# A change to a kernel

A Trainium2 kernel in raw Bass. Each change is traced through the code before it is run; then its result is given, and at the end why.

## The inputs

From the reference program:

~~~python
kernel_name = 'mk_perceiver_d1_seqx_r8_7a944b'
~~~

The reference program's inputs, by name, type and shape:

~~~text
x: float32 [4, 128, 128]
ctx_1024: float32 [4, 2048, 128]
mask_BxS2_bk0: bool [4, 2048]
L0_xattn_g1: float32 [128]
L0_xattn_b1: float32 [128]
L0_xattn_g2: float32 [128]
L0_xattn_b2: float32 [128]
L0_xattn_Wq: float32 [128, 1024]
L0_xattn_Wkv: float32 [128, 2048]
L0_xattn_Wout: float32 [1024, 128]
L0_attn_Wq: float32 [128, 128]
L0_attn_bq: float32 [128]
L0_attn_Wk: float32 [128, 128]
L0_attn_bk: float32 [128]
L0_attn_Wv: float32 [128, 128]
L0_attn_bv: float32 [128]
L0_attn_Wo: float32 [128, 128]
L0_attn_bo: float32 [128]
L0_ffn_router_weight: float32 [128, 8]
L0_ffn_w1: float32 [8, 128, 352]
L0_ffn_w2: float32 [8, 176, 128]
~~~

## The kernel

This version passes the check below. Parts that the changes do not touch are left out, as marked.

~~~python
from contextlib import ExitStack
import concourse.bass as bass
from concourse import mybir
ALU = mybir.AluOpType
ACT = mybir.ActivationFunctionType
AX_X = mybir.AxisListType.X
F32 = mybir.dt.float32
F16 = mybir.dt.float16
BF16 = mybir.dt.bfloat16
I32 = mybir.dt.int32
U8 = mybir.dt.uint8
EPS = 1e-5
MASKED = -1e30
OUTSIDE = -3e9
WINDOW = 32
def perceiver_block(nc, x, ctxt, mask, g1, b1, g2, b2, Wq, Wkv, Wout,
                    aWq, abq, aWk, abk, aWv, abv, aWo, abo, rw, w1, w2, out):
    B, L, D = x.shape
    S = ctxt.shape[1]
    INNER = Wq.shape[1]
    DH = 64
    H = INNER // DH
    NC = S // 128
    NP = NC // 2
    NJ = INNER // 128
    HG = H // 2
    GC = HG * L
    QB = H * L
    E, _, F2 = w1.shape
    F = F2 // 2
    FH = F // 2
    AH = 16
    DK = D // AH
    ASCALE = DK ** -0.5
    XSCALE = 1.0 / 8.0
    SHIFT = 4.0
    TSCALE = 2.0 ** -5
    BL = B * L
    with ExitStack() as ctx:
        def sb(name, shape, dt):
            return ctx.enter_context(nc.sbuf_tensor(name, shape, dt))
        def sem(name):
            return ctx.enter_context(nc.semaphore(name))
        ps = ctx.enter_context(nc.psum_tensor("ps", [128, 8, 512], F32))
# ... lines 45 to 47 left out
        fold = sb("fold", [128, 128], F32)
        gt = sb("gt", [128, 2, 128], F32)
        gb = sb("gb", [128, 4], F32)
# ... lines 51 to 83 left out
        reg = sb("reg", [128, 9216], F32)
        wq_s = reg[:, 0:1024]
        wkv_s = reg[:, 1024:3072]
# ... lines 87 to 94 left out
        th = reg[:, 2048:3072].bitcast(F16).rearrange("p (t n) -> p t n", t=2)
        tl = reg[:, 3072:4096].bitcast(F16).rearrange("p (t n) -> p t n", t=2)
        on = reg[:, 4096:4608].rearrange("p (h d) -> p h d", h=HG)
        oT = reg[:, 4608:5632].rearrange("p (j n) -> p j n", j=NJ)
        rT = reg[0:64, 5632:5696].bitcast(F16)
        mbias = reg[:, 6000:6000 + B * NC]
        mt = reg[:, 5696:5696 + (NP + 1) * H].rearrange("p (u h) -> p u h", h=H)
        rinv = sb("rinv", [128, HG], F32)
        wv = sb("wv", [128, 2, 2, H, DH + 1], F16)
        wo_s = sb("wo_s", [128, NJ, D], F32)
        c32 = reg[:, 6100:6100 + B * 2 * H].rearrange("p (b t h) -> p b t h", b=B, t=2)
        mall = sb("mall", [128, H], F32)
        r32 = sb("r32", [128, 2, H], F32)
        rhl = sb("rhl", [128, 2, 2, H], F16)
# ... lines 109 to 150 left out
            r_log r_exp f_y f_t f_g f_o f_acc out_sent ready_out pre""".split()
        s = {n: sem(n) for n in names}
        mask_rows = mask.rearrange("b (c k) -> (b c) k", c=NP)
        x_rows = x.rearrange("b l d -> l b d")
        out_rows = out.rearrange("b l d -> l b d")
        ctx_rows = ctxt.rearrange("b (p c k) d -> b p k c d", p=NP, c=2)
        T_WK, T_WQ, T_WV, T_LT, T_QT, T_QQ = 0, 4, 5, 7, 8, 16
        N_FILL = T_QQ + H
        block = ctx.enter_context(nc.Block())
        def counts(eng):
            n = eng.value_load(pack[0:1, 0:1], min_val=0, max_val=2 ** 24)
            off = eng.value_load(pack[0:1, 1:2], min_val=0, max_val=2 ** 24)
            return (lambda b: nc.s_assert_within(eng.snap((n >> (b * 6)) & 63), 2, NC, skip_runtime_bounds_check_because="clamped when packed"),
                    lambda b: nc.s_assert_within(eng.snap((off >> (b * 6)) & 63), 0, 3 * NC, skip_runtime_bounds_check_because="clamped when packed"),
                    lambda b: nc.s_assert_within(eng.snap((n >> (b * 6 + 1)) & 31), 1, NP, skip_runtime_bounds_check_because="clamped when packed"),
                    lambda b: nc.s_assert_within(eng.snap((off >> (b * 6 + 1)) & 31), 0, 3 * NP, skip_runtime_bounds_check_because="clamped when packed"))
        def prepared(e, part):
            src = ps[:, 2 * (e % 4):2 * (e % 4) + 2, :]
            flat = src.rearrange("p k n -> p (k n)")
            if e < T_WQ:
                return wk2[part][:, 4 * e:4 * e + 4, :, :].rearrange("p h t a -> p (h t a)"), flat
            if e < T_WV:
                return wqt[:, part, :], flat
            if e < T_LT:
                return wv[:, part, e - T_WV, :, 0:DH], src.rearrange("p k (h d) -> p (k h) d", h=8)
            if e < T_QT:
                return zlT[:].rearrange("p a b l -> p (a b l)"), src[:, 0, :].bitcast(F16)
            if e < T_QQ:
                k = 2 * (e - T_QT)
                rows = slice(64 * part, 128)
                return q2[rows, k:k + 2, :].rearrange("p h n -> p (h n)"), flat[rows]
            h = e - T_QQ
            return (qq[:, part, :, :, h * 128:h * 128 + 128],
                    src.rearrange("p t (b l) -> p t b l", b=B))
        @block.sync
        def _(sp):
            sp.dma_start(mk[:], mask_rows).then_inc(s["mask_in"], 16)
            sp.dma_start(wkv_s[:, 0:INNER], Wkv[:, 0:INNER]).then_inc(s["wk_in"], 16)
            sp.dma_start(xs[:], x_rows).then_inc(s["x_in"], 16)
            sp.dma_start(wq_s, Wq).then_inc(s["wq_in"], 16)
            sp.dma_start(wkv_s[:, INNER:], Wkv[:, INNER:]).then_inc(s["wv_in"], 16)
            sp.dma_start(wo_s[:], Wout.rearrange("(j p) d -> p j d", p=128)).then_inc(s["wo_in"], 16)
            sp.wait_ge(s["meta_done"], 1)
            _, _, pairs, _ = counts(sp)
            with sp.Fori(0, B // 2) as pair:
                for par in range(2):
                    b = 2 * pair + par
                    n = pairs(b)
                    sp.wait_ge(s["slab_free"], b + 1)
                    sp.sem_inc(s["passed_sp"], 1)
                    with sp.Fori(0, n) as i:
                        sp.dma_start(raw_pairs[:, par, bass.ds(i, 1), :, :].rearrange("p o c d -> p (o c) d"),
                                     ctx_rows[bass.ds(b, 1), bass.ds(NP - 1 - i, 1), :, :, :]
                                     .rearrange("a o k c d -> (a o k) c d")).then_inc(s[f"ctx_in{par}"], 16)
            sp.wait_ge(s["slab_free"], B + 2)
            sp.dma_start(w1_s, w1.rearrange("e h f -> h e f")).then_inc(s["late_in"], 16)
            sp.wait_ge(s["c_done"], 1)
            sp.dma_start(w2_s, w2.rearrange("e (c f) d -> f (e c) d", c=2)).then_inc(s["late_in"], 16)
            sp.dma_start(rw_s, rw).then_inc(s["late_in"], 16)
            for k, w in enumerate((aWq, aWk, aWv, aWo)):
                sp.dma_start(aw[:, k, :], w).then_inc(s["late_in"], 16)
            for k, v in enumerate((abq, abk)):
                sp.dma_start(ab[:, k:k + 1], v.rearrange("(p o) -> p o", o=1)).then_inc(s["late_in"], 16)
            for k, v in enumerate((abv, abo)):
                sp.dma_start(abr[:, k, :], v.rearrange("(o d) -> o d", o=1).broadcast_to([128, 128])
                             ).then_inc(s["late_in"], 16)
            sp.wait_ge(s["ready_out"], 1)
            sp.dma_start(out_rows, xs[:]).then_inc(s["out_sent"], 16)
            sp.wait_ge(s["out_sent"], 16)
        LATE = 16 * 11
        @block.gpsimd
        def _(pool):
            order = [0]
            def link(ins):
                order[0] += 1
                ins.then_inc(s["const_done"], 1)
                pool.wait_ge(s["const_done"], order[0])
            for k, v in enumerate((g2, b2)):
                pool.dma_start(gb[:, k + 2:k + 3], v.rearrange("(p o) -> p o", o=1)).then_inc(s["gb2_in"], 16)
            link(pool.memset(ident[:], 0.0))
            link(pool.affine_select(out=ident[:], in_=ident[:], compare_op=ALU.not_equal, fill=1.0,
                                    base=0, pattern=[[-1, 128]], channel_multiplier=1))
            link(pool.iota(weight[:].rearrange("p (b c) -> p b c", b=B), [[0, B], [-2, NP]], base=NC,
                           channel_multiplier=0, allow_small_or_imprecise_dtypes=True))
            link(pool.affine_select(out=fold[:], in_=ident[:], compare_op=ALU.not_equal, fill=-1.0,
# ... lines 236 to 266 left out
            with pool.Fori(0, B // 2) as half:
                for par in range(2):
# ... lines 269 to 292 left out
                    with pool.Fori(0, n) as i:
# ... lines 294 to 306 left out
                        pool.wait_ge(s["z_hi"], u + 1)
                        pool.tensor_tensor(lo, rows, hi, ALU.subtract).then_inc(s["z_ready"], 1)
                    pool.wait_ge(s["z_ready"], off + n)
                    pool.sem_inc(s["slab_free"], 1)
            for k in range(2):
# ... lines 312 to 320 left out
        N_CONST = 6 + 5 + 12 + 2
        @block.tensor
        def _(pe):
            def half(e, k):
                return ps[:, 2 * (e % 4) + k, :]
            pe.wait_ge(s["const_done"], 5)
            pe.wait_ge(s["fl_done"], 3)
            pe.matmul(ps[0:1, 6, 0:B * NP], flag[:], ident[0:B * NP, 0:B * NP], start=True, stop=True)
            for c in range(2):
                mm = pe.transpose(ps[:, 7, c * B * NP:(c + 1) * B * NP], mkf[:, c * 128:c * 128 + 128],
                                  ident[0:B * NP, 0:B * NP])
            mm.then_inc(s["cnt_done"], 1)
            pe.wait_ge(s["gt_done"], 1)
            pe.wait_ge(s["wk_in"], 16)
            for h in range(H):
                e = T_WK + h // 4
                if h == 12:
                    pe.wait_ge(s["meta_done"], 1)
                    pe.wait_ge(s["mb_done"], 2)
                for r in range(0, 128, DH):
# ... lines 341 to 343 left out
                if h % 4 == 3:
                    mm.then_inc(s["fill"], 1)
            pe.wait_ge(s["wq_in"], 16)
            pe.wait_ge(s["lo"], T_WQ - 3)
            for k in range(2):
                mm = pe.matmul(half(T_WQ, k), gt[:, 1, :], wq_s[:, k * 512:k * 512 + 512], start=True, stop=True)
            mm.then_inc(s["fill"], 1)
            pe.wait_ge(s["wv_in"], 16)
            for t in range(2):
                e = T_WV + t
                if e >= 4:
                    pe.wait_ge(s["lo"], e - 3)
                for k in range(2):
                    mm = pe.matmul(half(e, k), gt[:, t, :], wkv_s[:, INNER + k * 512:INNER + k * 512 + 512],
                                   start=True, stop=True)
                mm.then_inc(s["fill"], 1)
            pe.wait_ge(s["lat_ready"], 1)
            pe.wait_ge(s["lo"], T_LT - 3)
            for hl in range(2):
                for b in range(B):
                    c = (hl * B + b) * 128
                    mm = pe.transpose(half(T_LT, 0).bitcast(F16)[:, c:c + 128], zl[:, b, hl, :], identh[:])
            mm.then_inc(s["fill"], 1)
            def three(dst, ah, al, bh, bl):
                pe.matmul(dst, ah, bh, start=True, stop=False)
                pe.matmul(dst, ah, bl, start=False, stop=False)
                return pe.matmul(dst, al, bh, start=False, stop=True)
            latT = [zlT[:, k, :, :].rearrange("p b l -> p (b l)") for k in range(2)]
            pe.wait_ge(s["lo"], T_LT + 1)
            for h in range(H):
                e = T_QT + h // 2
                if h % 2 == 0 and e - 3 > T_LT + 1:
                    pe.wait_ge(s["lo"], e - 3)
                w = [wqt[:, k, h * DH:h * DH + DH] for k in range(2)]
                for k, m in ((0, 0), (0, 1), (1, 0)):
# ... lines 379 to 381 left out
                if h % 2 == 1:
                    mm.then_inc(s["fill"], 1)
            for h in range(H):
                e = T_QQ + h
                pe.wait_ge(s["lo"], e - 3)
                for t in range(2):
                    for k in range(2):
                        mm = pe.matmul(half(e, t), wk2[k][:, h, t, :], q2[:, h, :], start=(k == 0), stop=(k == 1))
                mm.then_inc(s["fill"], 1)
            pe.wait_ge(s["lo"], N_FILL - 2)
            for b in range(B):
                for h in range(H):
                    for k in range(2):
                        mm = pe.matmul(ps[:, 2, b * 32 + 2 * h:b * 32 + 2 * h + 2], q2[:, h, b * 128:b * 128 + 128],
                                       wk2[k][:, h, :, 127], start=(k == 0), stop=(k == 1))
            mm.then_inc(s["c_done"], 1)
            number, before, pairs, pairs_before = counts(pe)
            pe.wait_ge(s["lo"], N_FILL)
            def turn_pair(u):
                pe.wait_ge(s["z_ready"], u + 1)
                pe.wait_ge(s["zT_copied"], u + 1)
                for c in range(2):
                    for hl in range(2):
                        w = (2 * c + hl) * 128
                        mm = pe.transpose(ps[:, 0, :].bitcast(F16)[:, w:w + 128],
                                          zc_pairs[:, bass.ds(u, 1), c, hl, :].rearrange("p o d -> p (o d)"), identh[:])
                mm.then_inc(s["zT_fill"], 1)
            def turn_pairs(b):
                n, off = pairs(b), pairs_before(b)
                with pe.Fori(0, n) as i:
                    turn_pair(off + i)
            def turn_shifts(b):
                pe.wait_ge(s["r_ready"], b + 1)
                pe.wait_ge(s["rT_copied"], b + 1)
                pe.sem_inc(s["passed_pe"], 1)
                pe.transpose(ps[0:64, 3, :].bitcast(F16)[:, 0:128],
                             rhl[:].rearrange("p a t h -> p (a t h)"), identh[:]).then_inc(s["rT_done"], 1)
            def maxima(b, first, last):
                n, off = pairs(b), pairs_before(b)
                base = 4 * off + 2 * b
                def query(h, t):
                    c = h * 128
                    return qq[:, 0, t, bass.ds(b, 1), c:c + 128].rearrange("p o n -> p (o n)")
                def latent_step(k):
                    pe.wait_ge(s["q_max"], base + k + 1)
                    keys = zlT[:, 0, bass.ds(b, 1), :].rearrange("p o d -> p (o d)")
                    for m in range(8):
                        mm = pe.matmul(ps[:, 4 + 2 * k + m // 4, m % 4 * 128:m % 4 * 128 + 128], query(8 * k + m, 1), keys,
                                       start=m % 4 == 0, stop=m % 4 == 3, skip_group_check=True)
                    mm.then_inc(s["q_scores"], 1)
                def pair(i):
                    pe.wait_ge(s["zT_copied"], off + i + 2)
                    pe.sem_inc(s["passed_pe"], 1)
                    keys = zcT_pairs[:, bass.ds(off + i, 1), :, 0, :].rearrange("p o c d -> p (o c) d")
                    for k in range(4):
                        pe.wait_ge(s["q_max"], base + 4 * i + k + 3)
                        for j in range(2):
                            bank = ps[:, 4 + 2 * (k % 2) + j, :]
                            for m in range(2):
                                pe.matmul(bank[:, m * 256:m * 256 + 256], query(4 * k + 2 * j + m, 0), keys,
                                          start=m == 0, stop=False, skip_group_check=True)
                            mm = pe.matmul(bank, identb[:, bass.ds(NP * b + NP - 1 - i, 1)].broadcast_to([128, 128]),
                                           mkb[:, None, :].broadcast_to([128, 2, 256]), start=False, stop=True,
                                           skip_group_check=True)
                        mm.then_inc(s["q_scores"], 1)
                latent_step(0)
                latent_step(1)
                if not last:
                    turn_pairs(b + 1)
                if not first:
                    turn_shifts(b - 1)
                with pe.Fori(0, n) as i:
                    pair(i)
            turn_pairs(0)
            maxima(0, True, False)
            with pe.Fori(1, B - 1) as b:
                maxima(b, False, False)
            maxima(B - 1, False, True)
            turn_shifts(B - 1)
            SC, T1, T2, UB = 0, 2, 4, 6
            def at(tile, hl, idx):
                if tile is zlT:
                    return tile[:, hl, bass.ds(idx, 1), :].rearrange("p o d -> p (o d)")
                return tile[:, bass.ds(idx, 1), hl, :].rearrange("p o d -> p (o d)")
# ... lines 466 to 480 left out
            def turn_heads(b, g):
                pe.wait_ge(s["on_ready"], 2 * b + g + 1)
                for k in range(4):
                    mm = pe.transpose(ps[:, UB, k * 128:k * 128 + 128],
                                      on[:, 2 * k:2 * k + 2, :].rearrange("p h d -> p (h d)"), ident[:])
                mm.then_inc(s["oT_fill"], 1)
            def project(b):
                pe.wait_ge(s["oT_copied"], 2 * b + 3)
                for j in range(NJ):
                    mm = pe.matmul(ps[:, UB + 1, 0:128], oT[:, j, :], wo_s[:, j, :],
                                   start=(j == 0), stop=(j == NJ - 1))
                mm.then_inc(s["xo_done"], 1)
# ... lines 493 to 497 left out
                    def scores(zT, t, u):
                        for k in range(2):
                            pe.wait_ge(s["exp_done"], 2 * u + k + 1)
                            c = g * GC + k * 512
                            rhs = [qq[:, a, t, bass.ds(b, 1), c:c + 512].rearrange("p o n -> p (o n)")
                                   for a in range(2)]
                            three(ps[:, SC + k, :], zT[0], zT[1], rhs[0], rhs[1]).then_inc(s["sc_ready"], 1)
                    def values(z, dst, u, alone):
                        for k in range(2):
                            pe.wait_ge(s["p_ready"], 2 * u + k + 3)
                            d = ps[:, dst + k, :]
                            pe.matmul(d, z[0], ph[:, k, :], start=alone, stop=False, skip_group_check=True)
                            pe.matmul(d, z[0], pl[:, k, :], start=False, stop=False, skip_group_check=True)
                            mm = pe.matmul(d, z[1], ph[:, k, :], start=False, stop=alone, skip_group_check=True)
                            mm.then_inc(s["pv_done"], 1)
# ... lines 513 to 536 left out
            def turn_norm(k):
                pe.wait_ge(s["lat_ready"], k + 2)
                for b in range(B):
                    mm = pe.transpose(ps[:, 0, b * 128:b * 128 + 128], xn[:, b, :], ident[:])
                mm.then_inc(s["xT_fill"], 1)
                pe.wait_ge(s["xT_done"], 1 if k == 0 else 3)
# ... lines 543 to 552 left out
            STEPS = 4 * B
            def local_scores(k):
                b, g = k // 4, k % 4
                pe.wait_ge(s["a_done"], b + 1)
                if k >= 3:
                    pe.wait_ge(s["a_exp"], k - 2)
                pe.matmul(ps[:, k % 3, :], qTa[32 * g:32 * g + 32, b * 128:b * 128 + 128],
                          kblk[32 * g:32 * g + 32, b, :, :].rearrange("p h k -> p (h k)"), start=True, stop=False)
                pe.matmul(ps[:, k % 3, :], identb[:], band[:, None, :].broadcast_to([128, 4, 128]),
                          start=False, stop=True).then_inc(s["a_s"], 1)
            def local_turn(k):
                pe.wait_ge(s["a_exp"], k + 1)
                if k >= 2:
                    pe.wait_ge(s["a_trc"], k - 1)
                for m in range(4):
                    mm = pe.transpose(ps[:, 4 + k % 2, m * 128:m * 128 + 128], pa[:, 4 * (k % 4) + m, :], ident[:])
                mm.then_inc(s["a_tr"], 1)
            def local_values(k):
                b, g = k // 4, k % 4
                pe.wait_ge(s["a_trc"], k + 1)
                if b >= 2 and g == 0:
                    pe.wait_ge(s["a_o"], b - 1)
                for m in range(4):
                    c = 9 * (4 * g + m)
                    mm = pe.matmul(ps[:, 3 + 3 * (b % 2), c:c + 9], paT[:, 4 * (k % 4) + m, :], va[:, b, 4 * g + m, :],
                                   start=True, stop=True)
                mm.then_inc(s["a_pv"], 1)
# ... lines 580 to 602 left out
            def expert_out(e):
                pe.wait_ge(s["f_g"], 2 * e + 2)
                if e >= 2:
                    pe.wait_ge(s["f_acc"], B * (e - 1))
                for b in range(B):
                    for k in range(2):
                        mm = pe.matmul(ps[:, 6 + e % 2, b * 128:b * 128 + 128],
                                       gT[0:FH, 2 * e + k, b * 128:b * 128 + 128], w2_s[:, 2 * e + k, :],
                                       start=(k == 0), stop=(k == 1))
                mm.then_inc(s["f_o"], 1)
# ... lines 613 to 621 left out
                    mm.then_inc(s["f_y"], 1)
                if e >= 1:
                    expert_out(e - 1)
            expert_out(E - 1)
        @block.scalar
        def _(act):
            for k, v in enumerate((g1, b1)):
                act.dma_start(gb[:, k:k + 1], v.rearrange("(p o) -> p o", o=1)).then_inc(s["gb_in"], 16)
            act.sem_inc(s["zT_copied"], 1)
            act.sem_inc(s["rT_copied"], 1)
            act.sem_inc(s["row_set"], 64)
            act.sem_inc(s["exp_done"], 2)
            act.sem_inc(s["oT_copied"], 1)
            def copy(o, i):
                return act.activation(o, i, ACT.Copy)
            for e in range(N_FILL):
                act.wait_ge(s["fill"], e + 1)
                if e == T_WV:
                    act.wait_ge(s["pool_fold"], 4)
                copy(*prepared(e, 0)).then_inc(s["hi"], 1)
            act.wait_ge(s["meta_done"], 1)
            number, before, pairs, pairs_before = counts(act)
            def turned_pairs(b):
                n, off = pairs(b), pairs_before(b)
                with act.Fori(0, n) as i:
                    u = off + i
                    act.wait_ge(s["zT_fill"], u + 1)
                    act.sem_inc(s["passed_act"], 1)
                    copy(zcT_pairs[:, bass.ds(u, 1), :, :, :].rearrange("p o c a k -> p (o c a k)"),
                         ps[:, 0, :].bitcast(F16)[:, 0:512]).then_inc(s["zT_copied"], 1)
            def shifts(b):
                act.wait_ge(s["rT_done"], b + 2)
                act.wait_ge(s["row_set"], 64 * b + 64)
                copy(rT, ps[0:64, 3, :].bitcast(F16)[:, 0:128]).then_inc(s["rT_copied"], 1)
                act.wait_ge(s["rT_copied"], b + 2)
                for k in range(4):
                    act.dma_start(qq[127:128, k // 2, k % 2, bass.ds(b, 1), :].rearrange("p o (h l) -> p (o h) l", h=H),
                                  rT[H * k:H * k + H, :]).then_inc(s["row_set"], 16)
            turned_pairs(0)
            turned_pairs(1)
            with act.Fori(1, B - 1) as b:
                turned_pairs(b + 1)
                shifts(b - 1)
            shifts(B - 2)
            shifts(B - 1)
            def batch(b, first):
                n, off = number(b), before(b)
# ... lines 669 to 671 left out
                    def exps(u, bias):
                        for k in range(2):
                            act.wait_ge(s["sc_ready"], 2 * u + k + 1)
                            act.wait_ge(s["p_ready"], 2 * u + k + 1)
                            act.sem_inc(s["passed_act"], 1)
                            act.activation(p32[:, k, :], ps[:, k, :], ACT.Exp, bias=bias, scale=XSCALE
                                           ).then_inc(s["exp_done"], 1)
                    def sums(t, u):
                        act.wait_ge(s["pv_done"], 2 * u + 4)
                        act.activation(th[:, t, :], ps[:, 2 + 2 * t:4 + 2 * t, :].rearrange("p k n -> p (k n)"),
                                       ACT.Copy, scale=TSCALE).then_inc(s["t_hi"], 1)
# ... lines 683 to 691 left out
            def turned(b, g):
                act.wait_ge(s["oT_fill"], 2 * b + g + 2)
                act.wait_ge(s["xo_done"], b + 1)
                copy(oT[:, 4 * g:4 * g + 4, :].rearrange("p j n -> p (j n)"), ps[:, 6, :]
                     ).then_inc(s["oT_copied"], 1)
# ... lines 697 to 731 left out
        def _(dve):
            dve.sem_inc(s["slab_free"], 2)
            dve.sem_inc(s["q_max"], 2)
            dve.sem_inc(s["rT_done"], 1)
# ... lines 736 to 743 left out
            def link(ins):
                order[0] += 1
                ins.then_inc(s["seq"], 1)
                dve.wait_ge(s["seq"], order[0])
            def norm(src, k):
                moments(src)
                return rows(src, k)
            def moments(src):
                for b in range(B):
                    ins = dve.bn_stats(stl[:, b, :], src[:, b, :])
                link(ins)
                for b in range(B):
                    ins = dve.bn_aggr(mvl[:, b, :], stl[:, b, :])
                link(ins)
                dve.tensor_scalar(rsl[:], mvl[:, :, 1], EPS, None, ALU.add).then_inc(s["stat_ready"], 1)
            def rows(src, k):
                dve.wait_ge(s["rs_ready"], k + 1)
                for b in range(B):
                    ins = dve.tensor_scalar(xn[:, b, :], src[:, b, :], mvl[:, b, 0:1], rsl[:, b:b + 1],
                                            ALU.subtract, ALU.mult)
                return ins
# ... lines 765 to 767 left out
            for b in range(B):
                dve.memset(place[:, :, b:b + 1], float(64 ** b))
            dve.wait_ge(s["mask_in"], 16)
            dve.tensor_copy(mkf[:], mk[:]).then_inc(s["fl_done"], 1)
            dve.wait_ge(s["fl_done"], 2)
            dve.tensor_reduce(flag[:], mkf[:], AX_X, ALU.max).then_inc(s["fl_done"], 1)
            dve.wait_ge(s["cnt_done"], 1)
            dve.tensor_scalar(mbc[:].rearrange("p b i c -> p (b i) c"), ps[:, 7, 0:64].rearrange("p (c i) -> p i c", c=2), 1.0, -MASKED, ALU.subtract, ALU.mult).then_inc(s["mb_done"], 1)
            dve.tensor_scalar(mkb[0:B * NP, :], mkf[:], 1.0, -MASKED, ALU.subtract, ALU.mult).then_inc(s["mb_done"], 1)
            link(dve.tensor_tensor(lastc[:], ps[0:1, 6, 0:B * NP], weight[:], ALU.mult))
            link(dve.tensor_reduce(metaf[:, 0:4], lastc[:].rearrange("p (b i) -> p b i", b=B), AX_X, ALU.max))
            link(dve.tensor_scalar(metaf[:, 0:4], metaf[:, 0:4], 2.0, None, ALU.max))
            dve.tensor_copy(metaf[:, 5:6], metaf[:, 0:1])
# ... lines 781 to 783 left out
            link(dve.tensor_tensor(metaf[:, 7:8], metaf[:, 10:11], metaf[:, 1:2], ALU.add))
            link(dve.tensor_tensor(place[:], place[:], metaf[:].rearrange("p (k b) -> p k b", b=B), ALU.mult))
            link(dve.tensor_reduce(packf[:], place[:], AX_X, ALU.add))
            dve.tensor_copy(pack[:], packf[:]).then_inc(s["meta_done"], 1)
            dve.wait_ge(s["x_in"], 16)
            moments(xs)
            dve.wait_ge(s["const_done"], 5)
            dve.wait_ge(s["gb_in"], 32)
            dve.wait_ge(s["gb2_in"], 32)
            for t in range(2):
                dve.tensor_scalar(gt[:, t, 0:127], fold[:, 0:127], gb[:, 2 * t:2 * t + 1], None, ALU.mult)
                ins = dve.tensor_copy(gt[:, t, 127:128], gb[:, 2 * t + 1:2 * t + 2])
            ins.then_inc(s["gt_done"], 1)
            dve.wait_ge(s["meta_done"], 1)
            number, before, pairs, pairs_before = counts(dve)
            loaded = dve.value_load(pack[0:1, 2:3], min_val=0, max_val=2 ** 24)
            link(rows(xs, 0))
            link(norm(xn, 1))
            link(dve.memset(xn[:, :, 127:128], 1.0))
            xnf = xn[:]
            link(dve.tensor_copy(zl[:, :, 0, :], xnf))
            dve.tensor_tensor(zl[:, :, 1, :], xnf, zl[:, :, 0, :], ALU.subtract).then_inc(s["lat_ready"], 1)
            def low(e):
                dve.wait_ge(s["hi"], e + 1)
                if e == T_LT:
                    dve.sem_inc(s["lo"], 1)
                    return
                o, i = prepared(e, 1)
                high = o if T_QT <= e < T_QQ else prepared(e, 0)[0]
                dve.tensor_tensor(o, i, high, ALU.subtract).then_inc(s["lo"], 1)
            def context_moments(b):
                par = b % 2
# ... lines 816 to 819 left out
                dve.sem_inc(s["passed_dve"], 1)
                with dve.Fori(0, n) as i:
                    for c in range(2):
                        ins = dve.bn_stats(st[:].rearrange("p s (i c) k -> p s i c k", c=2)[:, par, bass.ds(i, 1), c, :]
                                           .rearrange("p o k -> p (o k)"),
                                           raw_pairs[:, par, bass.ds(i, 1), c, :].rearrange("p o k -> p (o k)"))
                    ins.then_inc(s["ctx_bn"], 1)
            after = {T_WQ: 0, T_WV + 1: 1, T_QT + 5: 2, T_QQ + 3: 3}
            for e in range(N_FILL):
# ... lines 829 to 831 left out
            dve.wait_ge(s["c_done"], 1)
            for t in range(2):
                ins = dve.tensor_copy(c32[:, :, t, :], ps[:, 2, 0:128].rearrange("p (b h t) -> p b h t", b=B, t=2)[:, :, :, t])
            link(ins)
            for i in range(NP):
                dve.tensor_copy(mbias.rearrange("p (b i c) -> p b i c", b=B, c=2)[:, :, i, :], mbc[:, :, NP - 1 - i, :])
            dve.memset(mt, 2 * MASKED).then_inc(s["r_seq"], 1)
            with dve.Fori(0, B) as b:
                n, off = pairs(b), pairs_before(b)
                base = 4 * off + 2 * b
                dve.wait_ge(s["r_seq"], 4 * b + 1)
                dve.sem_inc(s["passed_dve"], 1)
                for k in range(2):
                    dve.wait_ge(s["q_scores"], base + k + 1)
                    dve.tensor_reduce(mt[:, 0, 8 * k:8 * k + 8],
                                      ps[:, 4 + 2 * k:6 + 2 * k, :].rearrange("p k (h n) -> p (k h) n", n=128),
                                      AX_X, ALU.max).then_inc(s["q_max"], 1)
                with dve.Fori(0, n) as i:
                    for k in range(4):
                        w = 4 + 2 * (k % 2)
                        dve.wait_ge(s["q_scores"], base + 4 * i + k + 3)
                        dve.tensor_reduce(mt[:, bass.ds(i + 1, 1), 4 * k:4 * k + 4].rearrange("p o h -> p (o h)"),
                                          ps[:, w:w + 2, :].rearrange("p k (h n) -> p (k h) n", n=256),
                                          AX_X, ALU.max).then_inc(s["q_max"], 1)
                dve.wait_ge(s["q_max"], base + 4 * n + 4)
                dve.sem_inc(s["passed_dve"], 1)
                dve.tensor_reduce(mall[:], mt.rearrange("p u h -> p h u"), AX_X, ALU.max).then_inc(s["r_seq"], 1)
                dve.wait_ge(s["r_seq"], 4 * b + 2)
                dve.tensor_tensor(r32[:], c32[:, bass.ds(b, 1), :, :].rearrange("p o t h -> p (o t) h"),
                                  mall[:, None, :].broadcast_to([128, 2, H]), ALU.subtract).then_inc(s["r_seq"], 1)
                dve.memset(mt, 2 * MASKED).then_inc(s["r_seq"], 1)
                dve.wait_ge(s["r_seq"], 4 * b + 4)
                dve.wait_ge(s["rT_done"], b + 1)
                dve.tensor_scalar(rhl[:, 0, :, :], r32[:], SHIFT / XSCALE, None, ALU.add).then_inc(s["r_seq"], 1)
                dve.wait_ge(s["r_seq"], 4 * b + 5)
                dve.scalar_tensor_tensor(out=rhl[:, 1, :, :], in0=r32[:], scalar=SHIFT / XSCALE, in1=rhl[:, 0, :, :],
                                         op0=ALU.add, op1=ALU.subtract).then_inc(s["r_ready"], 1)
            def normalise(b, g):
                q = 2 * b + g
                dve.wait_ge(s["u_done"], q + 2)
                uv = ps[:, 6:8, 0:4 * (DH + 1)].rearrange("p k (h d) -> p k h d", h=4)
                dve.reciprocal(rinv[:].rearrange("p (k h) -> p k h", k=2), uv[:, :, :, DH]).then_inc(s["u_inv"], 1)
                dve.wait_ge(s["u_inv"], q + 1)
                dve.wait_ge(s["oT_fill"], q + 1)
                for k in range(2):
                    ins = dve.tensor_tensor(on[:, 4 * k:4 * k + 4, :], uv[:, k, :, 0:DH],
                                            rinv[:, 4 * k:4 * k + 4, None].broadcast_to([128, 4, DH]), ALU.mult)
                ins.then_inc(s["on_ready"], 1)
            def residual(b):
                dve.wait_ge(s["xo_done"], b + 2)
                row = xs[:, bass.ds(b, 1), :].rearrange("p o d -> p (o d)")
                dve.tensor_tensor(row, ps[:, 7, 0:128], row, ALU.add).then_inc(s["x1_done"], 1)
            def batch(b, first):
                n, off = number(b), before(b)
                for g in range(2):
                    base = 2 * (off + b) + g * (n + 1)
                    def split(u):
                        for k in range(2):
                            dve.wait_ge(s["exp_done"], 2 * u + k + 3)
                            dve.wait_ge(s["pv_done"], 2 * u + k + 1)
                            dve.tensor_copy(ph[:, k, :], p32[:, k, :]).then_inc(s["p_hi"], 1)
                            dve.wait_ge(s["p_hi"], 2 * u + k + 1)
                            dve.tensor_tensor(pl[:, k, :], p32[:, k, :], ph[:, k, :], ALU.subtract
                                              ).then_inc(s["p_ready"], 1)
                    def sums(t, count):
                        dve.wait_ge(s["t_hi"], 2 * (2 * b + g) + count)
                        dve.scalar_tensor_tensor(out=tl[:, t, :],
                                                 in0=ps[:, 2 + 2 * t:4 + 2 * t, :].rearrange("p k n -> p (k n)"),
                                                 scalar=TSCALE, in1=th[:, t, :], op0=ALU.mult, op1=ALU.subtract
                                                 ).then_inc(s["t_lo"], 1)
# ... lines 902 to 991 left out
            def combine(e):
                dve.wait_ge(s["f_o"], e + 1)
                if e >= 1:
                    dve.wait_ge(s["f_acc"], B * e)
                for b in range(B):
                    dve.scalar_tensor_tensor(out=xs[:, b, :], in0=ps[:, 6 + e % 2, b * 128:b * 128 + 128],
                                             scalar=pr[:, b, e:e + 1], in1=xs[:, b, :],
                                             op0=ALU.mult, op1=ALU.add).then_inc(s["f_acc"], 1)
# ... lines 1000 to 1014 left out
_INS = ["x", "ctx_1024", "mask_BxS2_bk0", "L0_xattn_g1", "L0_xattn_b1", "L0_xattn_g2", "L0_xattn_b2",
# ... lines 1016 to 1018 left out
def kernel(**inputs):
# ... lines 1020 to 1025 left out
    for name in _INS:
        a = _np.ascontiguousarray(inputs[name])
        arrays[f"in_{name}"] = a
        args.append(nc.dram_tensor(f"in_{name}", a.shape, _mybir.dt.from_np(a.dtype), kind="ExternalInput").ap())
    args.append(nc.dram_tensor("out_x", (4, 128, 128), F32, kind="ExternalOutput").ap())
# ... lines 1031 to 1034 left out
~~~

## The check

Each version is built for the chip and then run in the instruction-level simulator with its race detector on. The run must end, and the outputs must be finite and agree with the reference within bounds. A version can fail by a data race, a semaphore race, a deadlock, NaN or inf, wrong values, a read of memory that it has not written, or a refusal by the build. The simulator fills memory that was never written with NaN and refuses most reads of bytes that still belong to an earlier tile. The race detector takes semaphore waits and drains, with what follows from them, as order. Queue order serves between TensorE's matmuls and transposes, except in the row-tile case below; on another engine it does not order a compute instruction's write after an earlier compute instruction's read, whatever the distance. It also counts as data races, when nothing orders them, two engines on one PSUM bank and 32-partition quadrant, reads included; two matmuls from different row tiles of one tiling mode into one bank and quadrant; and two Pool instructions in which different Q7 cores both read or both write the same 16 partitions, the cores being counted from each operand's start partition. A wait on an engine's compute instruction covers its earlier compute instructions. Most reads of SBUF or PSUM bytes last written under another tensor's name are refused, padding included.

## Change 1, to the kernel above

~~~diff
--- before.py
+++ after.py
@@ -98,7 +98,7 @@
         oT = reg[:, 4608:5632].rearrange("p (j n) -> p j n", j=NJ)
         rT = reg[0:64, 5632:5696].bitcast(F16)
         mbias = reg[:, 6000:6000 + B * NC]
-        mt = reg[:, 5696:5696 + (NP + 1) * H].rearrange("p (u h) -> p u h", h=H)
+        mt = [reg[:, c:c + (NP + 1) * H].rearrange("p (u h) -> p u h", h=H) for c in (5696, 6400)]
         rinv = sb("rinv", [128, HG], F32)
         wv = sb("wv", [128, 2, 2, H, DH + 1], F16)
         wo_s = sb("wo_s", [128, NJ, D], F32)
@@ -154,7 +154,7 @@
         x_rows = x.rearrange("b l d -> l b d")
         out_rows = out.rearrange("b l d -> l b d")
         ctx_rows = ctxt.rearrange("b (p c k) d -> b p k c d", p=NP, c=2)
-        T_WK, T_WQ, T_WV, T_LT, T_QT, T_QQ = 0, 4, 5, 7, 8, 16
+        T_WK, T_WQ, T_LT, T_WV, T_QT, T_QQ = 0, 4, 5, 6, 8, 16
         N_FILL = T_QQ + H
         block = ctx.enter_context(nc.Block())
         def counts(eng):
@@ -169,11 +169,11 @@
             flat = src.rearrange("p k n -> p (k n)")
             if e < T_WQ:
                 return wk2[part][:, 4 * e:4 * e + 4, :, :].rearrange("p h t a -> p (h t a)"), flat
-            if e < T_WV:
+            if e == T_WQ:
                 return wqt[:, part, :], flat
-            if e < T_LT:
+            if T_WV <= e < T_QT:
                 return wv[:, part, e - T_WV, :, 0:DH], src.rearrange("p k (h d) -> p (k h) d", h=8)
-            if e < T_QT:
+            if e == T_LT:
                 return zlT[:].rearrange("p a b l -> p (a b l)"), src[:, 0, :].bitcast(F16)
             if e < T_QQ:
                 k = 2 * (e - T_QT)
@@ -225,8 +225,7 @@
                 order[0] += 1
                 ins.then_inc(s["const_done"], 1)
                 pool.wait_ge(s["const_done"], order[0])
-            for k, v in enumerate((g2, b2)):
-                pool.dma_start(gb[:, k + 2:k + 3], v.rearrange("(p o) -> p o", o=1)).then_inc(s["gb2_in"], 16)
+            pool.dma_start(gb[:, 3:4], b2.rearrange("(p o) -> p o", o=1)).then_inc(s["gb2_in"], 16)
             link(pool.memset(ident[:], 0.0))
             link(pool.affine_select(out=ident[:], in_=ident[:], compare_op=ALU.not_equal, fill=1.0,
                                     base=0, pattern=[[-1, 128]], channel_multiplier=1))
@@ -348,15 +347,7 @@
             for k in range(2):
                 mm = pe.matmul(half(T_WQ, k), gt[:, 1, :], wq_s[:, k * 512:k * 512 + 512], start=True, stop=True)
             mm.then_inc(s["fill"], 1)
-            pe.wait_ge(s["wv_in"], 16)
-            for t in range(2):
-                e = T_WV + t
-                if e >= 4:
-                    pe.wait_ge(s["lo"], e - 3)
-                for k in range(2):
-                    mm = pe.matmul(half(e, k), gt[:, t, :], wkv_s[:, INNER + k * 512:INNER + k * 512 + 512],
-                                   start=True, stop=True)
-                mm.then_inc(s["fill"], 1)
+            number, before, pairs, pairs_before = counts(pe)
             pe.wait_ge(s["lat_ready"], 1)
             pe.wait_ge(s["lo"], T_LT - 3)
             for hl in range(2):
@@ -364,6 +355,14 @@
                     c = (hl * B + b) * 128
                     mm = pe.transpose(half(T_LT, 0).bitcast(F16)[:, c:c + 128], zl[:, b, hl, :], identh[:])
             mm.then_inc(s["fill"], 1)
+            pe.wait_ge(s["wv_in"], 16)
+            for t in range(2):
+                e = T_WV + t
+                pe.wait_ge(s["lo"], e - 3)
+                for k in range(2):
+                    mm = pe.matmul(half(e, k), gt[:, t, :], wkv_s[:, INNER + k * 512:INNER + k * 512 + 512],
+                                   start=True, stop=True)
+                mm.then_inc(s["fill"], 1)
             def three(dst, ah, al, bh, bl):
                 pe.matmul(dst, ah, bh, start=True, stop=False)
                 pe.matmul(dst, ah, bl, start=False, stop=False)
@@ -395,7 +394,6 @@
                         mm = pe.matmul(ps[:, 2, b * 32 + 2 * h:b * 32 + 2 * h + 2], q2[:, h, b * 128:b * 128 + 128],
                                        wk2[k][:, h, :, 127], start=(k == 0), stop=(k == 1))
             mm.then_inc(s["c_done"], 1)
-            number, before, pairs, pairs_before = counts(pe)
             pe.wait_ge(s["lo"], N_FILL)
             def turn_pair(u):
                 pe.wait_ge(s["z_ready"], u + 1)
@@ -453,10 +451,8 @@
                 with pe.Fori(0, n) as i:
                     pair(i)
             turn_pairs(0)
-            maxima(0, True, False)
-            with pe.Fori(1, B - 1) as b:
-                maxima(b, False, False)
-            maxima(B - 1, False, True)
+            for b in range(B):
+                maxima(b, b == 0, b == B - 1)
             turn_shifts(B - 1)
             SC, T1, T2, UB = 0, 2, 4, 6
             def at(tile, hl, idx):
@@ -625,7 +621,7 @@
             expert_out(E - 1)
         @block.scalar
         def _(act):
-            for k, v in enumerate((g1, b1)):
+            for k, v in enumerate((g1, b1, g2)):
                 act.dma_start(gb[:, k:k + 1], v.rearrange("(p o) -> p o", o=1)).then_inc(s["gb_in"], 16)
             act.sem_inc(s["zT_copied"], 1)
             act.sem_inc(s["rT_copied"], 1)
@@ -634,13 +630,13 @@
             act.sem_inc(s["oT_copied"], 1)
             def copy(o, i):
                 return act.activation(o, i, ACT.Copy)
+            act.wait_ge(s["meta_done"], 1)
+            number, before, pairs, pairs_before = counts(act)
             for e in range(N_FILL):
                 act.wait_ge(s["fill"], e + 1)
                 if e == T_WV:
                     act.wait_ge(s["pool_fold"], 4)
                 copy(*prepared(e, 0)).then_inc(s["hi"], 1)
-            act.wait_ge(s["meta_done"], 1)
-            number, before, pairs, pairs_before = counts(act)
             def turned_pairs(b):
                 n, off = pairs(b), pairs_before(b)
                 with act.Fori(0, n) as i:
@@ -659,7 +655,7 @@
                                   rT[H * k:H * k + H, :]).then_inc(s["row_set"], 16)
             turned_pairs(0)
             turned_pairs(1)
-            with act.Fori(1, B - 1) as b:
+            for b in range(1, B - 1):
                 turned_pairs(b + 1)
                 shifts(b - 1)
             shifts(B - 2)
@@ -771,6 +767,13 @@
             dve.tensor_copy(mkf[:], mk[:]).then_inc(s["fl_done"], 1)
             dve.wait_ge(s["fl_done"], 2)
             dve.tensor_reduce(flag[:], mkf[:], AX_X, ALU.max).then_inc(s["fl_done"], 1)
+            dve.wait_ge(s["const_done"], 5)
+            dve.wait_ge(s["gb_in"], 48)
+            dve.wait_ge(s["gb2_in"], 16)
+            for t in range(2):
+                dve.tensor_scalar(gt[:, t, 0:127], fold[:, 0:127], gb[:, 2 * t:2 * t + 1], None, ALU.mult)
+                ins = dve.tensor_copy(gt[:, t, 127:128], gb[:, 2 * t + 1:2 * t + 2])
+            ins.then_inc(s["gt_done"], 1)
             dve.wait_ge(s["cnt_done"], 1)
             dve.tensor_scalar(mbc[:].rearrange("p b i c -> p (b i) c"), ps[:, 7, 0:64].rearrange("p (c i) -> p i c", c=2), 1.0, -MASKED, ALU.subtract, ALU.mult).then_inc(s["mb_done"], 1)
             dve.tensor_scalar(mkb[0:B * NP, :], mkf[:], 1.0, -MASKED, ALU.subtract, ALU.mult).then_inc(s["mb_done"], 1)
@@ -787,13 +790,6 @@
             dve.tensor_copy(pack[:], packf[:]).then_inc(s["meta_done"], 1)
             dve.wait_ge(s["x_in"], 16)
             moments(xs)
-            dve.wait_ge(s["const_done"], 5)
-            dve.wait_ge(s["gb_in"], 32)
-            dve.wait_ge(s["gb2_in"], 32)
-            for t in range(2):
-                dve.tensor_scalar(gt[:, t, 0:127], fold[:, 0:127], gb[:, 2 * t:2 * t + 1], None, ALU.mult)
-                ins = dve.tensor_copy(gt[:, t, 127:128], gb[:, 2 * t + 1:2 * t + 2])
-            ins.then_inc(s["gt_done"], 1)
             dve.wait_ge(s["meta_done"], 1)
             number, before, pairs, pairs_before = counts(dve)
             loaded = dve.value_load(pack[0:1, 2:3], min_val=0, max_val=2 ** 24)
@@ -806,6 +802,7 @@
             def low(e):
                 dve.wait_ge(s["hi"], e + 1)
                 if e == T_LT:
+                    dve.wait_ge(s["lo"], e)
                     dve.sem_inc(s["lo"], 1)
                     return
                 o, i = prepared(e, 1)
@@ -835,37 +832,48 @@
             link(ins)
             for i in range(NP):
                 dve.tensor_copy(mbias.rearrange("p (b i c) -> p b i c", b=B, c=2)[:, :, i, :], mbc[:, :, NP - 1 - i, :])
-            dve.memset(mt, 2 * MASKED).then_inc(s["r_seq"], 1)
-            with dve.Fori(0, B) as b:
+            def latent_step(b, k):
+                base = 4 * pairs_before(b) + 2 * b
+                dve.wait_ge(s["q_scores"], base + k + 1)
+                dve.tensor_reduce(mt[b % 2][:, 0, 8 * k:8 * k + 8],
+                                  ps[:, 4 + 2 * k:6 + 2 * k, :].rearrange("p k (h n) -> p (k h) n", n=128),
+                                  AX_X, ALU.max).then_inc(s["q_max"], 1)
+            def batch_maxima(b):
+                dve.wait_ge(s["q_max"], 4 * (pairs_before(b) + pairs(b)) + 2 * b + 4)
+                dve.sem_inc(s["passed_dve"], 1)
+                dve.tensor_reduce(mall[:], mt[b % 2].rearrange("p u h -> p h u"), AX_X, ALU.max
+                                  ).then_inc(s["r_seq"], 1)
+            def batch_shifts(b):
+                dve.wait_ge(s["r_seq"], 4 * b + 3)
+                dve.tensor_tensor(r32[:], c32[:, b, :, :], mall[:, None, :].broadcast_to([128, 2, H]), ALU.subtract
+                                  ).then_inc(s["r_seq"], 1)
+                dve.memset(mt[b % 2], 2 * MASKED).then_inc(s["r_seq"], 1)
+                dve.wait_ge(s["r_seq"], 4 * b + 5)
+                dve.wait_ge(s["rT_done"], b + 1)
+                dve.tensor_scalar(rhl[:, 0, :, :], r32[:], SHIFT / XSCALE, None, ALU.add).then_inc(s["r_seq"], 1)
+                dve.wait_ge(s["r_seq"], 4 * b + 6)
+                dve.scalar_tensor_tensor(out=rhl[:, 1, :, :], in0=r32[:], scalar=SHIFT / XSCALE, in1=rhl[:, 0, :, :],
+                                         op0=ALU.add, op1=ALU.subtract).then_inc(s["r_ready"], 1)
+            for k in range(2):
+                dve.memset(mt[k], 2 * MASKED).then_inc(s["r_seq"], 1)
+            dve.wait_ge(s["r_seq"], 2)
+            for b in range(B):
                 n, off = pairs(b), pairs_before(b)
-                base = 4 * off + 2 * b
-                dve.wait_ge(s["r_seq"], 4 * b + 1)
-                dve.sem_inc(s["passed_dve"], 1)
-                for k in range(2):
-                    dve.wait_ge(s["q_scores"], base + k + 1)
-                    dve.tensor_reduce(mt[:, 0, 8 * k:8 * k + 8],
-                                      ps[:, 4 + 2 * k:6 + 2 * k, :].rearrange("p k (h n) -> p (k h) n", n=128),
-                                      AX_X, ALU.max).then_inc(s["q_max"], 1)
+                latent_step(b, 0)
+                if b >= 1:
+                    batch_maxima(b - 1)
+                latent_step(b, 1)
+                if b >= 1:
+                    batch_shifts(b - 1)
                 with dve.Fori(0, n) as i:
                     for k in range(4):
                         w = 4 + 2 * (k % 2)
-                        dve.wait_ge(s["q_scores"], base + 4 * i + k + 3)
-                        dve.tensor_reduce(mt[:, bass.ds(i + 1, 1), 4 * k:4 * k + 4].rearrange("p o h -> p (o h)"),
+                        dve.wait_ge(s["q_scores"], 4 * (off + i) + 2 * b + k + 3)
+                        dve.tensor_reduce(mt[b % 2][:, bass.ds(i + 1, 1), 4 * k:4 * k + 4].rearrange("p o h -> p (o h)"),
                                           ps[:, w:w + 2, :].rearrange("p k (h n) -> p (k h) n", n=256),
                                           AX_X, ALU.max).then_inc(s["q_max"], 1)
-                dve.wait_ge(s["q_max"], base + 4 * n + 4)
-                dve.sem_inc(s["passed_dve"], 1)
-                dve.tensor_reduce(mall[:], mt.rearrange("p u h -> p h u"), AX_X, ALU.max).then_inc(s["r_seq"], 1)
-                dve.wait_ge(s["r_seq"], 4 * b + 2)
-                dve.tensor_tensor(r32[:], c32[:, bass.ds(b, 1), :, :].rearrange("p o t h -> p (o t) h"),
-                                  mall[:, None, :].broadcast_to([128, 2, H]), ALU.subtract).then_inc(s["r_seq"], 1)
-                dve.memset(mt, 2 * MASKED).then_inc(s["r_seq"], 1)
-                dve.wait_ge(s["r_seq"], 4 * b + 4)
-                dve.wait_ge(s["rT_done"], b + 1)
-                dve.tensor_scalar(rhl[:, 0, :, :], r32[:], SHIFT / XSCALE, None, ALU.add).then_inc(s["r_seq"], 1)
-                dve.wait_ge(s["r_seq"], 4 * b + 5)
-                dve.scalar_tensor_tensor(out=rhl[:, 1, :, :], in0=r32[:], scalar=SHIFT / XSCALE, in1=rhl[:, 0, :, :],
-                                         op0=ALU.add, op1=ALU.subtract).then_inc(s["r_ready"], 1)
+            batch_maxima(B - 1)
+            batch_shifts(B - 1)
             def normalise(b, g):
                 q = 2 * b + g
                 dve.wait_ge(s["u_done"], q + 2)
~~~

### Trace

1. The hunks in order.
- `mt` becomes two views of `reg`, at columns 5696 and 6400.
- The event order changes: T_LT is 5 and T_WV is 6. `prepared` is adapted.
- The g2 load moves from Pool to ScalarE, so `gb2_in` totals 16 and `gb_in` 48.
- TensorE reads the counts earlier and does the latent transposes (banks 2 and 3) before the value weights (banks 4 to 7).
- TensorE's batch loop over `maxima` is unrolled, and so is ScalarE's middle loop.
- ScalarE waits for `meta_done` before its fills.
- VectorE builds `gt` before the counts. `low(T_LT)` gains a wait on `lo`.
- VectorE's maxima are split and skewed by one batch, with new `r_seq` numbers.

2. Sizes. The read `ps[:, 7, 0:64]` with c=2 gives B*NP=32. The output shape gives B=4, so NP=8. The view of `wv` agrees with H=16. One `mt` is 9*16=144 columns, so the views are 5696..5839 and 6400..6543. The printed neighbours are `rT` to 5695, `mbias` 6000..6063 and `c32` 6100..6227, and no printed view meets them. Could an earlier weight view lie at 6400? Both memsets follow `dve.wait_ge(s["c_done"], 1)`, which covers all fill matmuls of TensorE. Lines 87 to 94 are left out, so a late view such as `w2_s` at 6400 cannot be excluded or shown.

3. `prepared`. Events 0..3 give `wk2`, 4 gives `wqt`, 6 and 7 give `wv` with t=0 and 1, 5 gives `zlT` and 8..15 give `q2`. Each event is matched once. For e=5, `low` returns before it calls `prepared(e, 1)`.

4. Bank reuse in the fill.
- Event 5 uses bank 2, last used by event 1. `pe.wait_ge(s["lo"], T_LT - 3)` is 2, and `lo`=2 means event 1 has been subtracted.
- Event 6 waits for 3 (event 2, banks 4 and 5). Event 7 waits for 4 (event 3, banks 6 and 7).
- Before the queries the wait is `T_LT + 1` = 6. Event 8 needs event 4 done (5), and event 9 needs event 5 done (6).
- Event 10 has e-3=7>6 and waits for itself. All reuse is covered.

5. Does `lo`=6 also prove that `zlT` is written? VectorE waits `hi`>=6, then `lo`>=5, then increments. ScalarE's copy of event 5 raised `hi` to 6, so the queries read finished bytes. The new wait also keeps the sequencer increment behind the five engine increments, so `lo` has no ambiguous order there.

6. `pool_fold`. ScalarE's wait stays tied to T_WV and now stands at event 6, so the `zlT` copy of event 5 is no longer behind it. Does Pool touch `zlT`? Pool's fold lines are left out. The count of 4 fits the two-by-two blocks of `wv`, whose column DH is not filled by the printed copies. No printed line ties it to `zlT`.

7. `gt`. TensorE needs `const_done`>=5 and `fl_done`>=3 before `cnt_done`. VectorE raises `fl_done` to 3 before its new waits. ScalarE issues three loads of 16 before its `meta_done` wait, which makes 48, and Pool issues one. The columns are 0, 1, 2 and 3, as the `gt` reads need. The increment on the last copy covers the earlier `gt` writes. No cycle: `meta_done` needs only `cnt_done`, which needs no fill.

8. With `gt_done` earlier, TensorE can fill banks 0 to 5 while VectorE reads banks 6 and 7. Could event 3 collide in 6 and 7? At h=12 it waits `meta_done` 1 and `mb_done` 2, after the reads of `ps[:, 7, ...]` and `ps[0:1, 6, ...]`. Closed. That same `meta_done` wait precedes the moved `counts(pe)`, and ScalarE's own wait precedes its counts.

9. `r_seq`. The two memsets give 2, and the wait is for 2.
- Batch 0: maxima gives 3, and the wait `4*b+3` is 3. Differences and memset give 5 (wait 5). The high half gives 6 (wait 6).
- Batch 1: 7, 9, 10 against 7, 9, 10. Batch 3: 15, 17, 18 against 15, 17, 18.
- The order of issue is maxima(b), shifts(b), then maxima(b+1), so no increment is out of turn.

10. Overwrites on VectorE.
- `mall` of batch b is written after shifts(b-1), which waited past the `r32` subtraction that read the old one.
- `r32` is read by the last `rhl` instruction of b-1. The wait `4*b+3` is met by the later maxima reduction, and a wait on an engine's compute instruction covers its earlier compute instructions.
- `mt[0]` is cleared in shifts(0), waited at 5, and written for batch 2 later. For `mt[1]`, shifts(1) waits 9 before batch 3.
- The clear follows the `mall` reduction through `4*b+3`.
- Rows above n stay at the memset value and are read initialised.

11. `q_max`. After batch 0 it is 2+2+4n = 4n+4. The maxima wait for b=0 is 4*(0+n)+0+4, the same. It is now issued after the latent reduction of batch 1, which makes the value 4n+5. All increments after the initial ones come from one in-order engine, so the needed ones are included. With n=1 in each batch, batch 1 has base 6: total 12 = base+4+2, and TensorE's waits are unaltered.

12. Deadlock between TensorE and VectorE. For batch 1 VectorE needs `q_scores` for both latent steps before shifts(0). TensorE issues both before `turn_shifts(0)`. Its second step waits `q_max` >= base+2, reached when batch 0's reductions end. Shifts(0) wait `rT_done`>=1, preset. Shifts(3) wait for 4 = 1 + turns 0, 1, 2, and turn 2 is issued in iteration 3 before the pairs. `rhl` reuse is ordered by the same wait. `turn_pairs(b + 1)` needs Pool, whose moments VectorE issued in the fill loop. Closed.

13. Operands. `c32[:, b, :, :]` is [128, 2, 16], like `r32`. `bass.ds(b, 1)` with a Python b was already formed by `maxima(0, ...)`. Unrolling adds several snapped values; the Trainium skill does not say how many registers exist. One `passed_dve` increment per batch goes, and no printed line waits on it. `context_moments(1)` now follows event 7, before its users.

14. Weighing. No printed line yields a fault. The riskiest new access is the clear of `mt[b % 2]` beside the skewed reduction into the other half, closed by `dve.wait_ge(s["r_seq"], 4 * b + 3)` and `4 * b + 5`. Residual risk is the placement at column 6400 against unseen views, and register count. The forecast is a pass.

Verdict before the run: it passes the check (chance of passing: 82 in 100).

### Result

The version passed the check.

## Why change 1 passed

A near version failed with a semaphore race:

~~~text
SemaphoreRace: DVE (I-3960) increments semaphore 127:lo from 5 to 6 and is not ordered after PE (I-600)'s wait for it >= 3, which can be met by DVE (I-3909) (incremented it to 3) and also by this update: on hardware the wait may pass after either.
~~~

From that version to this one:

~~~diff
--- before.py
+++ after.py
@@ -330,6 +330,4 @@
                                   ident[0:B * NP, 0:B * NP])
             mm.then_inc(s["cnt_done"], 1)
-            pe.wait_ge(s["meta_done"], 1)
-            number, before, pairs, pairs_before = counts(pe)
             pe.wait_ge(s["gt_done"], 1)
             pe.wait_ge(s["wk_in"], 16)
@@ -350,4 +348,5 @@
                 mm = pe.matmul(half(T_WQ, k), gt[:, 1, :], wq_s[:, k * 512:k * 512 + 512], start=True, stop=True)
             mm.then_inc(s["fill"], 1)
+            number, before, pairs, pairs_before = counts(pe)
             pe.wait_ge(s["lat_ready"], 1)
             pe.wait_ge(s["lo"], T_LT - 3)
@@ -804,4 +803,5 @@
                 dve.wait_ge(s["hi"], e + 1)
                 if e == T_LT:
+                    dve.wait_ge(s["lo"], e)
                     dve.sem_inc(s["lo"], 1)
                     return
~~~

The weakest place is `low(T_LT)`. It writes nothing and raises `lo` with a bare `dve.sem_inc(s["lo"], 1)`, while the neighbouring events raise it on completing subtractions. A skill page says sequencer instructions wait for earlier ones to be dispatched, not completed.

In the old order T_LT was 7 and TensorE's next wait was `T_LT + 1` = 8, which needs all eight increments, so the bare one could not replace another. With T_LT at 5, TensorE waits for `e - 3` = 3 and 4 after the latent transposes. The wait `hi` >= 6 needs only the latent fill, which needed `lo` >= 2. The bare increment could therefore stand in for event 2's subtraction, and event 6 would overwrite banks 4 and 5 while VectorE still reads them.

The near version's message describes this: the increment "from 5 to 6" can also meet the PE wait "for it >= 3". Hunk 3 adds `dve.wait_ge(s["lo"], e)`. Five completed subtractions then come first, and both waits are already satisfiable without the bare increment. The rule about ambiguous increments comes from the message and the stated check. The overwrite on a chip is likely, not run.

The trace in hindsight. The forecast was right. Step 5 decided it: `lo` >= 5 keeps the bare increment behind five engine increments, though it did not name the waits for 3 and 4.

Step 1, "banks 2 and 3": the transposes write only bank 2, as step 4 has it. Step 7, "`meta_done` needs only `cnt_done`": VectorE now also passes `const_done` 5, `gb_in` 48 and `gb2_in` 16 first; those loads are issued before any wait on `meta_done`, so no cycle follows. Step 11, "total 12 = base+4+2": with n=1, `q_max` is 2+6+6 = 14 = base+8, which the maxima wait for batch 1 also gives.

Steps 2 and 6 rested on left-out lines and step 13 on an unknown register count. The pass settles the column 6400, `pool_fold` and register doubts for this check.

To carry over. When events on a counting semaphore are reordered, check whether a bare `sem_inc` among completion increments now precedes a partial-count wait, and whether the sequencer first waits for all earlier increments.
